# A change to a kernel

A Trainium2 kernel in raw Bass. Each change is traced through the code before it is run; then its result is given, and at the end why.

## The inputs

From the reference program:

~~~python
kernel_name = 'mk_vit_tower_d2_tok_img256_r4_a0c09e'
~~~

The reference program's inputs, by name, type and shape:

~~~text
x: float32 [8, 3, 128, 128]
L0_tok_Wp: float32 [768, 64]
L0_tok_bp: float32 [64]
L0_tok_W1: float32 [2, 64]
L0_tok_b1: float32 [64]
L0_tok_W2: float32 [64, 64]
L0_tok_b2: float32 [64]
L0_attn_Wq: float32 [512, 64]
L0_attn_Wk: float32 [64, 64]
L0_attn_Wv: float32 [64, 64]
L0_attn_Wo: float32 [64, 512]
L0_ffn_attention_mask: float32 [8, 1, 1, 1024]
L0_ffn_wr: float32 [64, 1]
L0_ffn_br: float32 [1]
L0_ffn_w1: float32 [64, 256]
L0_ffn_b1: float32 [256]
L0_ffn_w2: float32 [256, 64]
L0_ffn_b2: float32 [64]
L1_attn_edge_index: int32 [2, 16384]
L1_attn_edge_attr: float32 [16384, 3]
L1_attn_Wq: float32 [64, 64]
L1_attn_bq: float32 [64]
L1_attn_Wk: float32 [64, 64]
L1_attn_bk: float32 [64]
L1_attn_Wv: float32 [64, 64]
L1_attn_bv: float32 [64]
L1_attn_Wo: float32 [64, 64]
L1_attn_bo: float32 [64]
L1_attn_We: float32 [3, 8]
L1_attn_be: float32 [8]
L1_ffn_router_w: float32 [8, 64]
L1_ffn_w1: float32 [8, 64, 64]
L1_ffn_b1: float32 [8, 64]
L1_ffn_w2: float32 [8, 64, 64]
L1_ffn_b2: float32 [8, 64]
~~~

## The kernel

This version passes the check below. Parts that the changes do not touch are left out, as marked.

~~~python
import numpy as np
import concourse.bass as bass
from concourse import mybir
from contextlib import ExitStack
P = 128
BATCH, CH, SIDE, PATCH = 8, 3, 128, 16
NP = SIDE // PATCH
TOK = NP * NP
D = 64
HEADS = 8
HD = D // HEADS
EXPERTS = 8
HID = 4 * D
KX = CH * PATCH * PATCH // P
SC0 = 1.0 / float(np.sqrt(np.float32(8)))
SC0_INV = float(np.nextafter(np.float32(1) / np.float32(SC0), np.float32(4)))
FIELDS = {
    "wp": [("Wp", P, KX * D)],
    "pos": [("posW2", D + 2, D), ("posW1", 3, D), ("grid", 3, P)],
    "ident": [("ident", P, P)],
    "attn0": [("Wq0", P, 4 * D), ("Wk0", P, D), ("WoT", P, 4 * D), ("col_idx", P, 1), ("row_pow", P, 2)],
    "both": [("WvT", D, 2 * D), ("w1f", D, HID), ("wr", D, 1), ("Wq1", D, 2 * P), ("Wk1", D, 2 * P), ("Wv1", D, D)],
# ... lines 23 to 29 left out
TWICE = ("both",)
def width(group):
    return sum(n for _, _, n in FIELDS[group])
def vit_tower(nc, I, packs, out):
# ... lines 34 to 37 left out
    ALU = mybir.AluOpType
    ACT = mybir.ActivationFunctionType
    X = mybir.AxisListType.X
    NT = BATCH * TOK
    SLOTS = NT // P
    HALF = NT // 2
    EDGES = I["L1_attn_edge_index"].shape[1]
    ROWE = EDGES // P
    KSEL = max(1, TOK // 2) - 1
    EPS = 1e-5
    WARM = 12
    EXPO = 127
    ABSENT = D * EXPO
    ctx = ExitStack()
    with ctx:
        def sb(name, shape, dt=fp32):
            return ctx.enter_context(nc.sbuf_tensor(name, shape, dt))
        def sem(name):
            return ctx.enter_context(nc.semaphore(name))
        pack = {g: sb(f"pack_{g}", [P, width(g)]) for g in FIELDS}
        at = {}
# ... lines 59 to 72 left out
        WqP = at["Wq1"].rearrange("d (g n) -> d g n", g=2)
        WkP = at["Wk1"].rearrange("d (g n) -> d g n", g=2)
        Wv1, Wo1, bv_rep, bo_rep, WeB, bq1, bk1 = (at[n] for n in ("Wv1", "Wo1", "bv_rep", "bo_rep", "We", "bq1", "bk1"))
# ... lines 76 to 91 left out
        bq_scaled = sb("bq_scaled", [P, 2])
        G = sb("G", [P, HEADS, D])
# ... lines 94 to 110 left out
        xC = [sb(f"xC{i}", [P, HALF]) for i in range(3)]
# ... lines 112 to 132 left out
        WoS = sb("WoS", [P, SLOTS, HEADS, D])
        hid = sb("hid", [P, 2, NT])
        wdiag = sb("wdiag", [P, 4, TOK])
        wcol = sb("wcol", [P, 4])
        equal_h = sb("equal_h", [P, 4, TOK], bf16)
        tie_h = sb("tie_h", [P, 4, TOK], bf16)
        qT1 = sb("qT1", [P, 2, NT])
        kT1 = sb("kT1", [P, 2, NT])
        vB = sb("vB", [P, BATCH, 4, 2 * (HD + 1)])
        top1 = sb("top1", [P, SLOTS, HEADS])
        E1 = sb("E1", [P, SLOTS, HEADS, TOK])
        ET = sb("ET", [P, SLOTS, 4, P])
        rden = sb("rden", [P, SLOTS, HEADS])
        ctxn = sb("ctxn", [P, SLOTS, D])
        ctxT = sb("ctxT", [D, NT])
        lg = sb("lg", [P, SLOTS, EXPERTS])
        lgd = sb("lgd", [P, SLOTS, EXPERTS])
        lgt = sb("lgt", [P, SLOTS, EXPERTS])
        better = sb("better", [P, 3, SLOTS * EXPERTS, EXPERTS])
        erank = sb("erank", [P, SLOTS * EXPERTS])
        esel = sb("esel", [P, SLOTS, EXPERTS])
        esum = sb("esum", [P, SLOTS])
        mhalf = sb("mhalf", [P, SLOTS, EXPERTS])
        comb = sb("comb", [P, SLOTS, EXPERTS])
        combT = sb("combT", [EXPERTS, NT])
# ... lines 158 to 162 left out
        psum = ctx.enter_context(nc.psum_tensor("psum", [P, 8, 512], fp32))
        B = [psum[:, i, :] for i in range(8)]
# ... lines 165 to 167 left out
        in_attr, out_done = sem("in_attr"), sem("out_done")
        s_warm, const_half, const_edge, const_l1, const_moe = (sem(n) for n in
                                                               ("warm_ready", "const_half", "const_edge", "const_l1", "const_moe"))
        s_blk, s_centre, s_swap = sem("mean64_ready"), sem("centre_ready"), sem("swap_ready")
        s_posh, s_posh_ev, s_g, s_g_ev, s_bq = sem("posh_ps"), sem("posh_ready"), sem("g_ps"), sem("g_ready"), sem("bq_scaled")
        s_hot, s_expo, s_expo_ev = sem("onehot_ready"), sem("expo_ps"), sem("expo_read")
        s_key, s_keyT = sem("key_ready"), sem("keyT_ps")
        s_edge, s_attrT, s_attrT_ev = sem("edge_ready"), sem("attrT_ps"), sem("attrT_ready")
        s_eb, s_biasP, s_kb, s_kb_ev = sem("edgebias_ps"), sem("biasP_ready"), sem("kbias_ps"), sem("kbias_ready")
        s_emb = sem("emb_ps")
        s_h, s_hc, s_sq, s_var, s_lv, s_rs, s_x = (sem("h_ready"), sem("centred_ps"), sem("square_ready"), sem("variance_ps"),
# ... lines 179 to 181 left out
                                               sem("v0_ready"))
        s_sc0, s_mx0, s_sub0, s_exp0 = sem("scores0_ps"), sem("max0_done"), sem("shifted0_ps"), sem("exp0_done")
        s_sum0, s_rinv, s_wos, s_wosd = sem("sum0_done"), sem("rinv_ready"), sem("wos_ready"), sem("wos3_ready")
        s_m0, s_m0_ev, s_o0 = sem("mix0_ps"), sem("mix0_ready"), sem("attn0_ps")
        s_wr, s_hid, s_gelu, s_y = sem("weights_ps"), sem("hid_ps"), sem("gelu_ready"), sem("ffn_ps")
        s_cmp, s_rank, s_gate, s_yg, s_res = (sem("ahead_ready"), sem("rank_ps"), sem("gate_ready"), sem("gated_ready"),
                                              sem("residual_ready"))
        s_h2, s_hR = sem("h2_ready"), sem("h2_rows_ps")
        s_vec = sem("vector_step")
        s_q1, s_q1_ev, s_k1, s_k1_ev = sem("q1_ps"), sem("q1_ready"), sem("k1_ps"), sem("k1_ready")
        s_v1, s_v1_ev, s_h2b = sem("v1_ps"), sem("v1_ready"), sem("h2_bias_ready")
        s_sc1, s_mx1, s_sub1, s_exp1 = sem("scores1_ps"), sem("max1_done"), sem("shifted1"), sem("exp1_done")
        s_et, s_et_ev_a, s_et_ev_v, s_av = sem("ET_ps"), sem("ET_ready_act"), sem("ET_ready_dve"), sem("ctx_ps")
        s_ctx, s_ctxT, s_ctxT_ev, s_o1 = sem("ctx_ready"), sem("ctxT_ps"), sem("ctxT_ready"), sem("attn1_ps")
        s_h3, s_st, s_mv, s_v3, s_rstd = sem("h3_ready"), sem("stats_done"), sem("meanvar_done"), sem("var_ready"), sem("rstd_ready")
        s_xn, s_xt, s_xt_ev, s_res3 = sem("xn_ready"), sem("xT_ps"), sem("xT_ready"), sem("res3_ready")
        s_lg, s_lgd, s_lgt, s_comb = sem("logits_ps"), sem("logit_gap"), sem("logit_tanh"), sem("comb_ready")
        s_eh, s_eg, s_cr, s_gs = sem("expert_hid_ps"), sem("expert_gelu"), sem("comb_rep_ps"), sem("expert_scaled")
        s_ct, s_ct_ev, s_fin, s_out_v, s_out_a = sem("combT_ps"), sem("combT_ready"), sem("moe_ps"), sem("out_dve"), sem("out_act")
        s_c3, s_c3_ev = sem("comb3T_ps"), sem("comb3T_ready")
        C3 = B[3][0:3 * EXPERTS, 0:NT // 2].bitcast(bf16)
        block = ctx.enter_context(nc.Block())
        def bc(ap, axis, n):
            u = ap.unsqueeze(axis)
            shape = list(u.shape)
            shape[axis] = n
            return u.broadcast_to(shape)
        @block.sync
        def _(sp):
            def load(dst, src, s):
                sp.dma_start(dst, src).then_inc(s, 16)
# ... lines 213 to 228 left out
        def _(pool):
# ... lines 230 to 234 left out
            for c in range(2):
                half = slice(c * D, (c + 1) * D)
                gp.memset(mean64[half, half], 1.0 / D).then_inc(s_blk, 1)
                pool.wait_ge(s_blk, c + 2)
            gp.memset(eps[:, :], EPS).then_inc(s_blk, 1)
# ... lines 240 to 245 left out
            gp.tensor_copy(ident_h[:, :], ident).then_inc(const_moe, 1)
            gp.memset(ones_h[:, :], 1.0).then_inc(const_l1, 1)
            gp.memset(biasP[:, :, :], 0.0).then_inc(const_l1, 1)
            gp.memset(attr[:, :], 1.0).then_inc(const_l1, 1)
            gp.memset(vB[:, :, :, :], 0.0).then_inc(const_l1, 1)
            pool.wait_ge(const_l1, 4)
            for u in range(2):
                gp.memset(vB[u * TOK:(u + 1) * TOK, :, :, u * (HD + 1) + HD:u * (HD + 1) + HD + 1], 1.0).then_inc(const_l1, 1)
                pool.wait_ge(const_l1, 5 + u)
            def scaled_Wo(s):
                pool.wait_ge(s_rinv, s + 1)
                for u in range(1 if s == 3 else 0, 2):
                    gp.tensor_tensor(WoS[:, s, 4 * u:4 * u + 4, :].rearrange("p (b n) d -> p b n d", b=2),
                                     bc(WoT[:, 2 * u:2 * u + 2, :], 1, 2),
                                     bc(top0[:, 2, s, 4 * u:4 * u + 4].rearrange("p (b n) -> p b n", b=2), 3, D),
                                     ALU.mult).then_inc(s_wos, 1)
            scaled_Wo(0)
            scaled_Wo(1)
# ... lines 264 to 269 left out
            pool.wait_ge(s_x, 2)
            gp.tensor_tensor(resT[:, :], hT[1][:, :], xC[1][:, :], ALU.add).then_inc(s_res, 1)
            pool.wait_ge(in_moe, 16)
            gp.tensor_copy(sel3[:, :, :].rearrange("k q m -> k (q m)"), at["sel3"]).then_inc(const_moe, 1)
            pool.wait_ge(s_yg, 1)
            pool.wait_ge(s_res, 1)
            gp.tensor_tensor(hT[2][:, :], resT[:, :], yG[:, :], ALU.add).then_inc(s_h2, 1)
            pool.wait_ge(const_half, 1)
            for c in range(2):
# ... lines 279 to 281 left out
            for c in range(2):
                pool.wait_ge(s_xn, c + 1)
                sl = slice(2 * c, 2 * c + 2)
                gp.tensor_tensor(res3[:, sl, :], h3[:, sl, :], xn[:, sl, :], ALU.add).then_inc(s_res3, 1)
        @block.scalar
        def _(act):
            sc = nc.scalar
            act.dma_start(ids[:, :], I["L1_attn_edge_index"][1, :].rearrange("(p e) -> p e", p=P)).then_inc(in_ids, 16)
            act.dma_start(pack["pos"][0:D + 2, :], packs["pos"][0:D + 2, :]).then_inc(in_pos, 16)
            act.dma_start(Xt[:, :, 2:4, :], packs["x"][:, :, 2:4, :]).then_inc(in_x[1], 16)
            act.dma_start(pack["ident"][:, :], packs["ident"]).then_inc(in_ident, 16)
            sc.preload_act_table_set("natural_log_exp_and_others")
            def deviation(k):
                HC, V = ((B[1], B[2]), (B[7], B[0]), (B[0], B[1]))[k]
                act.wait_ge(s_hc, k + 1)
                sc.activation(sq[k][:, :], HC[:, 0:HALF], ACT.Square).then_inc(s_sq, 1)
                act.wait_ge(s_blk, 4)
                act.wait_ge(s_var, k + 1)
                sc.activation(lv[k][:, :], V[:, 0:HALF], ACT.Ln, bias=eps[:, 0:1]).then_inc(s_lv, 1)
                act.wait_ge(s_lv, k + 1)
                sc.activation(rs[k][:, :], lv[k][:, :], ACT.Exp, scale=-0.5).then_inc(s_rs, 1)
            act.wait_ge(s_posh, 1)
            sc.activation(posh[0:D, :], B[4][0:D, 0:P], ACT.Relu).then_inc(s_posh_ev, 1)
            act.wait_ge(s_emb, 1)
            sc.activation(hT[0][:, :], B[0][:, 0:HALF], ACT.Copy).then_inc(s_h, 1)
            deviation(0)
            for u in range(2):
                act.wait_ge(s_q0, 2 * u + 1)
                sc.activation(q0[:, 0, 2 * u:2 * u + 2, :], B[4 + u][:, :].rearrange("p (q t) -> p q t", q=2),
                              ACT.Copy).then_inc(s_q0_a, 1)
            act.wait_ge(s_v0, 1)
            sc.activation(v0[:, :, :], psum[:, 2:4, 0:HALF], ACT.Copy).then_inc(s_v0_ev, 1)
            def mixed(s):
                act.wait_ge(s_m0, s + 1)
                sc.activation(M0[:, s, :], B[2 * s][:, 0:D], ACT.Copy).then_inc(s_m0_ev, 1)
            for s in range(SLOTS):
                act.wait_ge(s_sub0, s + 1)
                sc.activation(E0[:, s, :, :].rearrange("p (m q) t -> p m (q t)", m=2), psum[:, 2 * s:2 * s + 2, 0:HALF],
                              ACT.Exp, scale=SC0).then_inc(s_exp0, 1)
                if s >= 2:
                    mixed(s - 2)
            mixed(2)
            mixed(3)
            act.wait_ge(in_mid, 16)
            sc.activation(bq_scaled[:, :], bq1, ACT.Copy, scale=SC0).then_inc(s_bq, 1)
            deviation(1)
            sc.preload_act_table(ACT.Gelu_apprx_tanh)
            for k in range(2):
                act.wait_ge(s_hid, k + 1)
                sc.activation(hid[:, k, :].rearrange("p (c t) -> p c t", c=2), psum[:, 2 * k:2 * k + 2, 0:HALF],
                              ACT.Gelu_apprx_tanh, bias=b1f[:, k:k + 1]).then_inc(s_gelu, 1)
            sc.preload_act_table_set("natural_log_exp_and_others")
            deviation(2)
            act.wait_ge(s_bq, 1)
            for c in range(2):
                act.wait_ge(s_q1, c + 1)
                for g in range(2):
                    sc.activation(qT1[:, g, c * HALF:(c + 1) * HALF], B[4 + 2 * c][:, g * HALF:(g + 1) * HALF],
                                  ACT.Identity, bias=bq_scaled[:, g:g + 1], scale=SC0).then_inc(s_q1_ev, 1)
            def exp1(s):
                act.wait_ge(s_sub1, s + 1)
                sc.activation(E1[:, s, :, :], E1[:, s, :, :], ACT.Exp).then_inc(s_exp1, 1)
            def et_copy(s):
                act.wait_ge(s_et, s + 1)
                bank = B[(2, 3, 6, 2)[s]]
                sc.activation(ET[:, s, :, :].rearrange("p q n -> p (q n)"), bank[:, :], ACT.Copy).then_inc(s_et_ev_a, 1)
            exp1(0)
            exp1(1)
            et_copy(0)
            et_copy(1)
            exp1(2)
            exp1(3)
            et_copy(2)
            sc.preload_act_table(ACT.Gelu)
            for c in range(2):
                act.wait_ge(s_ctxT, c + 1)
                bank = (B[7], B[0])[c]
                sc.activation(ctxT[:, c * HALF:(c + 1) * HALF], bank[0:D, 0:HALF], ACT.Copy).then_inc(s_ctxT_ev, 1)
            for c in range(2):
                act.wait_ge(s_xt, c + 1)
                sc.activation(xT[:, c * HALF:(c + 1) * HALF], B[c][0:D, 0:HALF], ACT.Copy).then_inc(s_xt_ev, 1)
            act.wait_ge(in_moe, 16)
            for q in range(4):
                if q == 2:
                    act.wait_ge(s_lgd, 1)
                    sc.activation(lgt[:, :, :], lgd[:, :, :], ACT.Tanh, scale=0.5).then_inc(s_lgt, 1)
                act.wait_ge(s_eh, q + 1)
                sc.activation(ge[:, q, :], B[4 + q][:, :], ACT.Gelu, bias=b1e[:, q:q + 1]).then_inc(s_eg, 1)
            act.wait_ge(s_ct, 1)
            sc.activation(combT[:, :], B[4][0:EXPERTS, :], ACT.Copy).then_inc(s_ct_ev, 1)
            act.wait_ge(s_fin, 1)
            act.wait_ge(s_out_v, 1)
            sc.activation(h4[:, 2:4, :].rearrange("p s d -> p (s d)"), B[5][:, P:2 * P], ACT.Copy).then_inc(s_out_a, 1)
        @block.vector
        def _(dve):
            ve = nc.vector
            step = [0]
            def link(ins):
                step[0] += 1
                ins.then_inc(s_vec, 1)
                dve.wait_ge(s_vec, step[0])
# ... lines 383 to 392 left out
            def hot(k):
                ve.tensor_tensor(onehot[:, 16 * k:16 * k + 16, :], bc(idb[:, k, :], 1, 16), iota16[:, :, :],
                                 ALU.is_equal).then_inc(s_hot, 1)
# ... lines 396 to 402 left out
            def normal(k):
                HC = (B[1], B[7], B[0])[k]
                dve.wait_ge(s_hc, k + 1)
                dve.wait_ge(s_rs, k + 1)
                ve.tensor_tensor(xC[k][:, :], HC[:, 0:HALF], rs[k][:, :], ALU.mult).then_inc(s_x, 1)
            dve.wait_ge(s_g, 1)
            ve.tensor_copy(G[:, 0:HEADS:2, :], B[6][:, 0:256].rearrange("p (q c) -> p q c", c=D)).then_inc(s_g_ev, 1)
# ... lines 410 to 419 left out
            def softmax0_max(s):
                S = psum[:, 2 * s:2 * s + 2, 0:HALF].rearrange("p m (q t) -> p m q t", t=TOK)
                dve.wait_ge(s_sc0, s + 1)
                ve.tensor_reduce(top0[:, 0, s, :].rearrange("p (m q) -> p m q", m=2), S, X, ALU.max,
                                 negate=True).then_inc(s_mx0, 1)
            def softmax0_sum(s):
                dve.wait_ge(s_exp0, s + 1)
                ve.tensor_reduce(top0[:, 1, s, :], E0[:, s, :, :], X, ALU.add).then_inc(s_sum0, 1)
                dve.wait_ge(s_sum0, s + 1)
                ve.reciprocal(top0[:, 2, s, :], top0[:, 1, s, :]).then_inc(s_rinv, 1)
# ... lines 430 to 435 left out
            link(ve.tensor_tensor(last[:, 2, :], last[:, 1, :], expo[:, :, 0], ALU.max))
            ve.tensor_scalar(last[:, 0, :], last[:, 2, :], float(D), col_idx, ALU.mult, ALU.add).then_inc(s_key, 1)
            softmax0_max(2)
            softmax0_sum(0)
# ... lines 440 to 449 left out
            ve.tensor_tensor(WoS[:, 3, 0:4, :].rearrange("p (b n) d -> p b n d", b=2),
                             bc(WoT[:, 0:2, :], 1, 2),
                             bc(top0[:, 2, 3, 0:4].rearrange("p (b n) -> p b n", b=2), 3, D),
                             ALU.mult).then_inc(s_wosd, 1)
            dve.wait_ge(s_h, 1)
            dve.wait_ge(s_o0, 4)
            for b in range(2):
                old, new = (h.rearrange("p (j b n) -> p j b n", j=2, n=TOK)[:, :, b, :] for h in (hT[0], hT[1]))
                ins = ve.tensor_tensor(new, old, B[1 + 4 * b][:, 0:P].rearrange("p (j n) -> p j n", j=2), ALU.add)
            ins.then_inc(s_h, 1)
            normal(1)
# ... lines 461 to 463 left out
            dve.wait_ge(in_mid, 16)
            link(ve.tensor_scalar(wB[:, :, :].rearrange("p b n -> p (b n)"), B[4][:, 0:HALF], br, None, ALU.add))
            link(ve.tensor_tensor(wdiag[:, :, :], wB[:, :, :], bc(eye2, 1, 4), ALU.mult))
            link(ve.tensor_reduce(wcol[:, :], wdiag[:, :, :], X, ALU.add))
            ve.tensor_tensor(ahead_h[:, :, :], wB[:, :, :], bc(wcol[:, :], 2, TOK), ALU.is_gt).then_inc(s_cmp, 1)
            link(ve.tensor_tensor(equal_h[:, :, :], wB[:, :, :], bc(wcol[:, :], 2, TOK), ALU.is_equal))
            ve.tensor_tensor(tie_h[:, :, :], equal_h[:, :, :], bc(earlier, 1, 4), ALU.mult).then_inc(s_cmp, 1)
            dve.wait_ge(s_rank, 1)
            ve.scalar_tensor_tensor(gateB[:, :], B[5][:, 0:HALF], float(TOK - 1 - KSEL), wB[:, :, :].rearrange("p b n -> p (b n)"),
                                    ALU.is_gt, ALU.mult).then_inc(s_gate, 1)
            dve.wait_ge(s_gate, 1)
            dve.wait_ge(s_y, 1)
            ve.tensor_tensor(yG[:, :], B[6][:, 0:HALF], gateB[:, :], ALU.mult).then_inc(s_yg, 1)
            dve.wait_ge(s_eb, 1)
            dve.wait_ge(const_l1, 2)
            ve.tensor_scalar(biasP[:, :, :].rearrange("j g (h k) -> j g h k", h=4)[:, :, :, HD:HD + 1].rearrange("j g h k -> j g (h k)"),
                             B[7][0:TOK, D:D + HEADS].rearrange("j (g h) -> j g h", g=2), edge[:, 1:2], None, ALU.mult).then_inc(s_biasP, 1)
            normal(2)
            dve.wait_ge(s_kb, 1)
            for g in range(2):
                ins = ve.tensor_scalar(kbias[:, g, :], B[7][:, g * TOK:(g + 1) * TOK], bk1[:, g:g + 1],
                                       None, ALU.add)
            ins.then_inc(s_kb_ev, 1)
            dve.wait_ge(s_kb_ev, 1)
            for c in range(2):
                dve.wait_ge(s_k1, c + 1)
                for g in range(2):
                    ve.tensor_tensor(kT1[:, g, c * HALF:(c + 1) * HALF].rearrange("p (b n) -> p b n", n=TOK),
                                     B[5 + 2 * c][:, g * HALF:(g + 1) * HALF].rearrange("p (b n) -> p b n", n=TOK),
                                     bc(kbias[:, g, :], 1, 4), ALU.add).then_inc(s_k1_ev, 1)
            dve.wait_ge(const_l1, 6)
            def softmax1_shift(s):
                c, j = s // 2, s % 2
                S = psum[:, 4 * c:4 * c + 4, j * P:(j + 1) * P].rearrange("p q (g t) -> p q g t", t=TOK)
                top = top1[:, s, :].rearrange("p (q g) -> p q g", g=2)
                dve.wait_ge(s_sc1, c + 1)
                ve.tensor_reduce(top, S, X, ALU.max).then_inc(s_mx1, 1)
                dve.wait_ge(s_mx1, s + 1)
                ve.tensor_tensor(E1[:, s, :, :].rearrange("p (q g) t -> p q g t", g=2), S, bc(top, 3, TOK),
                                 ALU.subtract).then_inc(s_sub1, 1)
            for s in range(SLOTS):
                softmax1_shift(s)
            dve.wait_ge(s_v1, 2)
            for u in range(2):
                half = slice(u * TOK, (u + 1) * TOK)
                ins = ve.tensor_tensor(vB[half, :, :, u * (HD + 1):u * (HD + 1) + HD].rearrange("p (c b) q k -> p c b q k", c=2),
                                       psum[half, 0:2, 0:HALF].rearrange("p c (b q k) -> p c b q k", b=4, k=HD)[:, :, :, 4 * u:4 * u + 4, :],
                                       bc(bc(bv_rep[half, :].rearrange("p (q k) -> p q k", k=HD)[:, 4 * u:4 * u + 4, :], 1, 4), 1, 2),
                                       ALU.add)
            ins.then_inc(s_v1_ev, 1)
            dve.wait_ge(s_et, 4)
            ve.tensor_copy(ET[:, 3, :, :].rearrange("p q n -> p (q n)"), B[2][:, :]).then_inc(s_et_ev_v, 1)
            for c in range(2):
                sl = slice(2 * c, 2 * c + 2)
                C = (B[4], B[5])[c][:, 0:2 * HEADS * (HD + 1)].rearrange("p (s q k) -> p s q k", s=2, k=HD + 1)
                dve.wait_ge(s_av, c + 1)
                link(ve.reciprocal(rden[:, sl, :], C[:, :, :, HD]))
                for g in range(2):
                    ins = ve.tensor_tensor(ctxn[:, sl, 32 * g:32 * g + 32].rearrange("p s (q k) -> p s q k", k=HD),
                                           C[:, :, g:HEADS:2, 0:HD], bc(rden[:, sl, g:HEADS:2], 3, HD), ALU.mult)
                ins.then_inc(s_ctx, 1)
            dve.wait_ge(s_hR, 1)
            ve.tensor_tensor(res2[:, :, :].rearrange("p (c j) d -> p c j d", c=2),
                             B[6][:, 0:HALF].rearrange("p (j c d) -> p c j d", j=2, c=2),
                             bc(bc(bo_rep, 1, 2), 1, 2), ALU.add).then_inc(s_h2b, 1)
            def ln_norm(c):
                dve.wait_ge(s_rstd, c + 1)
                for s in (2 * c, 2 * c + 1):
                    ins = ve.tensor_scalar(xn[:, s, :], h3[:, s, :], mv[:, s, 0:1], rstd[:, s:s + 1], ALU.subtract, ALU.mult)
                ins.then_inc(s_xn, 1)
            for c in range(2):
                sl = slice(2 * c, 2 * c + 2)
                dve.wait_ge(s_o1, c + 1)
                dve.wait_ge(s_h2b, 1)
                ve.tensor_tensor(h3[:, sl, :], res2[:, sl, :], (B[1], B[2])[c][:, 0:P].rearrange("p (s d) -> p s d", s=2),
                                 ALU.add).then_inc(s_h3, 1)
                dve.wait_ge(s_h3, c + 1)
                for s in (2 * c, 2 * c + 1):
# ... lines 542 to 545 left out
                dve.wait_ge(s_mv, 2 * c + 2)
                ve.tensor_scalar(var[:, 2 * c:2 * c + 2], mv[:, 2 * c:2 * c + 2, 1], EPS, None, ALU.add).then_inc(s_v3, 1)
            ln_norm(0)
            ln_norm(1)
            dve.wait_ge(s_lg, 1)
            link(ve.tensor_copy(lg[:, :, :].rearrange("p s e -> p (s e)"), B[3][:, 0:SLOTS * EXPERTS]))
            dve.wait_ge(in_moe, 16)
            other = bc(lg[:, :, :], 2, EXPERTS)
            own = bc(lg[:, :, :], 3, EXPERTS)
            bt = [better[:, n, :, :].rearrange("p (s e) f -> p s e f", e=EXPERTS) for n in range(3)]
            link(ve.tensor_tensor(bt[0], other, own, ALU.is_equal))
            link(ve.tensor_tensor(bt[1], bt[0], bc(earlier8, 1, SLOTS), ALU.mult))
            link(ve.tensor_tensor(bt[2], other, own, ALU.is_gt))
            link(ve.tensor_tensor(bt[0], bt[1], bt[2], ALU.add))
# ... lines 560 to 567 left out
            dve.wait_ge(s_lgt, 1)
            ve.scalar_tensor_tensor(comb[:, :, :], lgt[:, :, :], 1.0, mhalf[:, :, :], ALU.add, ALU.mult).then_inc(s_comb, 1)
            ve.scalar_tensor_tensor(comb3[:, :, 0, :], lgt[:, :, :], 1.0, mhalf[:, :, :], ALU.add, ALU.mult).then_inc(s_comb, 1)
            dve.wait_ge(s_comb, 2)
            link(ve.tensor_tensor(comb3[:, :, 1, :], comb[:, :, :], comb3[:, :, 0, :], ALU.subtract))
# ... lines 573 to 576 left out
            for q in range(4):
                dve.wait_ge(s_eg, q + 1)
                dve.wait_ge(s_cr, q + 1)
                ve.tensor_tensor(gs[:, q, :], ge[:, q, :], (B[2], B[1], B[0], B[3])[q][:, :], ALU.mult).then_inc(s_gs, 1)
            dve.wait_ge(s_fin, 1)
            ve.tensor_copy(h4[:, 0:2, :].rearrange("p s d -> p (s d)"), B[5][:, 0:P]).then_inc(s_out_v, 1)
        @block.tensor
        def _(pe):
            mm = nc.tensor.matmul
            rows = [slice(c * D, (c + 1) * D) for c in range(2)]
            def tr(o, i, n):
                return nc.tensor.transpose(o, i, ident[0:n, 0:n])
            def keep_clock(bank, n):
                for _ in range(n):
                    mm(B[bank][:, :], lhsT=warm[:, 0:P], rhs=warm[:, :], start=True, stop=True)
# ... lines 592 to 594 left out
            def embed(i):
                pe.wait_ge(in_x[i], 16)
                for q in range(2 * i, 2 * i + 2):
                    for c in range(2):
                        mm(B[0][rows[c], 0:HALF], lhsT=Wp[:, q, :], rhs=Xt[:, c, q, :], start=(q == 0), stop=False)
# ... lines 600 to 612 left out
            def last_rows(k):
                pe.wait_ge(s_hot, k + 1)
                pe.wait_ge(const_edge, 2)
                for j in range(16 * k, 16 * k + 16):
                    ins = mm(B[0][:, 2 * j:2 * j + 2], lhsT=onehot[:, j, :], rhs=row_pow[:, :], start=True, stop=True)
                ins.then_inc(s_expo, 1)
# ... lines 619 to 633 left out
            pe.wait_ge(s_x, 1)
            mm(B[1][:, 0:HALF], lhsT=swap[:, :], rhs=xC[0][:, :], start=True, stop=True).then_inc(s_xs, 1)
            pe.wait_ge(s_g_ev, 2)
            for u in range(2):
# ... lines 638 to 665 left out
            def shift0(s):
                pe.wait_ge(s_mx0, s + 1)
                for m in range(2):
                    ins = mm(B[2 * s + m][:, 0:HALF], lhsT=ident, rhs=bc(top0[:, 0, s, 4 * m:4 * m + 4], 2, TOK),
                             start=False, stop=True, skip_group_check=True)
                ins.then_inc(s_sub0, 1)
# ... lines 672 to 685 left out
            def out0(s):
                c, j = s // 2, s % 2
                pe.wait_ge(s_m0_ev, s + 1)
                pe.wait_ge(s_v0_ev, 1)
                pe.wait_ge(s_exp0, 3)
                for b in range(2):
                    tok = slice((2 * j + b) * TOK, (2 * j + b + 1) * TOK)
                    ins = mm(B[1 + 4 * b][rows[c], j * TOK:(j + 1) * TOK], lhsT=M0[rows[b], s, :], rhs=v0[rows[b], c, tok],
                             start=True, stop=True)
                ins.then_inc(s_o0, 1)
# ... lines 696 to 709 left out
            pe.wait_ge(s_exp0, 2)
            tr(B[3][0:TOK, 0:P], last[:, 0, :], P).then_inc(s_keyT, 1)
            mix0(0)
            out0(0)
# ... lines 714 to 726 left out
            pe.wait_ge(in_mid, 16)
            keep_clock(2, 5)
            pe.wait_ge(s_edge, 1)
            pe.wait_ge(s_x, 2)
            for k in range(2):
                for c in range(2):
                    ins = mm(B[2 * k + c][:, 0:HALF], lhsT=w1f[rows[c], k * P:(k + 1) * P],
                             rhs=xC[1][rows[c], :], start=True, stop=True)
                ins.then_inc(s_hid, 1)
                if k == 0:
                    for c in range(2):
                        ins = mm(B[4][rows[c], 0:HALF], lhsT=wr[rows[c], :].broadcast_to([D, D]), rhs=xC[1][rows[c], :],
                                 start=True, stop=True)
                    ins.then_inc(s_wr, 1)
            pe.wait_ge(in_attr, 16)
            pe.wait_ge(const_l1, 3)
            tr(B[7][0:4, 0:TOK], attr[:, :], TOK).then_inc(s_attrT, 1)
            for c in range(2):
                mm(B[6][rows[c], 0:HALF], lhsT=b2f, rhs=bc(ones_row, 1, 2), start=True, stop=False)
            pe.wait_ge(s_attrT_ev, 1)
            mm(B[7][0:TOK, D:D + HEADS], lhsT=attrT[:, :], rhs=WeB, start=True, stop=True).then_inc(s_eb, 1)
            keep_clock(5, 4)
            for k in range(2):
                pe.wait_ge(s_gelu, k + 1)
                for c in range(2):
                    ins = mm(B[6][rows[c], 0:HALF], lhsT=w2f[:, k, :], rhs=hid[:, k, c * HALF:(c + 1) * HALF], start=False,
                             stop=(k == 1))
            ins.then_inc(s_y, 1)
            pe.wait_ge(const_l1, 1)
            for n, bits in enumerate((ahead_h, tie_h)):
                pe.wait_ge(s_cmp, n + 1)
                for c in range(2):
                    ins = mm(B[5][rows[c], 0:HALF], lhsT=ones_h[rows[c], :], rhs=bits[rows[c], :, :].rearrange("p b n -> p (b n)"),
                             start=(n == 0), stop=(n == 1))
            ins.then_inc(s_rank, 1)
            pe.wait_ge(s_res, 1)
            mm(B[0][:, 0:HALF], lhsT=centre[:, :], rhs=resT[:, :], start=True, stop=False)
            keep_clock(4, 3)
            pe.wait_ge(s_yg, 1)
            mm(B[0][:, 0:HALF], lhsT=centre[:, :], rhs=yG[:, :], start=False, stop=True).then_inc(s_hc, 1)
            pe.wait_ge(s_biasP, 1)
            for g in range(2):
                ins = mm(B[7][:, g * TOK:(g + 1) * TOK], lhsT=biasP[:, g, :], rhs=ident[0:TOK, 0:TOK],
                         start=True, stop=True)
            ins.then_inc(s_kb, 1)
            pe.wait_ge(s_sq, 3)
            mm(B[1][:, 0:HALF], lhsT=mean64[:, :], rhs=sq[2][:, :], start=True, stop=True).then_inc(s_var, 1)
            keep_clock(4, 5)
            pe.wait_ge(s_x, 3)
            for W, first, done in ((WqP, 4, s_q1), (WkP, 5, s_k1)):
                if first == 5:
                    pe.wait_ge(s_kb_ev, 1)
                for g in range(2):
                    for c in range(2):
                        ins = mm(B[first + 2 * c][:, g * HALF:(g + 1) * HALF], lhsT=W[rows[c], g, :], rhs=xC[2][rows[c], :],
                                 start=True, stop=True)
                        if g == 1:
                            ins.then_inc(done, 1)
            def scores1(c):
                pe.wait_ge(s_q1_ev, 2 * c + 2)
                pe.wait_ge(s_k1_ev, 2 * c + 2)
                for j in range(2):
                    for g in range(2):
                        col = (2 * j + g) * TOK
                        for hh in range(4):
                            rows_ = slice(32 * hh, 32 * hh + HD + 1)
                            for b in range(2):
                                tok = c * HALF + j * P + b * TOK
                                ins = mm(B[4 * c + hh][b * D:(b + 1) * D, col:col + TOK], lhsT=qT1[rows_, g, tok:tok + TOK],
                                         rhs=kT1[rows_, g, tok:tok + TOK], start=True, stop=True)
                ins.then_inc(s_sc1, 1)
            def values1(c):
                pe.wait_ge(s_sub1, 2)
                for b in range(4):
                    for u in range(2):
                        ins = mm(B[c][rows[u], b * D:(b + 1) * D], lhsT=xC[2][rows[c], b * TOK:(b + 1) * TOK],
                                 rhs=Wv1[rows[c], :], start=True, stop=True)
                ins.then_inc(s_v1, 1)
            def probsT(s):
                pe.wait_ge(s_exp1, s + 1)
                bank = B[(2, 3, 6, 2)[s]]
                for q in range(4):
                    ins = tr(bank[:, q * P:(q + 1) * P], E1[:, s, 2 * q:2 * q + 2, :], P)
                ins.then_inc(s_et, 1)
            def context(c):
                for j in range(2):
                    s = 2 * c + j
                    if s < 3:
                        pe.wait_ge(s_et_ev_a, s + 1)
                    else:
                        pe.wait_ge(s_et_ev_v, 1)
                    for q in range(4):
                        for b in range(2):
                            col = (j * 4 + q) * 2 * (HD + 1)
                            ins = mm((B[4], B[5])[c][b * D:(b + 1) * D, col:col + 2 * (HD + 1)],
                                     lhsT=ET[:, s, q, b * TOK:(b + 1) * TOK], rhs=vB[:, 2 * s + b, q, :], start=True, stop=True)
                ins.then_inc(s_av, 1)
            scores1(0)
            pe.wait_ge(s_k1_ev, 4)
            keep_clock(4, 8)
            scores1(1)
            values1(0)
            values1(1)
            probsT(0)
            probsT(1)
            pe.wait_ge(s_sub1, 4)
            keep_clock(7, 4)
            probsT(2)
            pe.wait_ge(s_v1_ev, 1)
            context(0)
            keep_clock(7, 3)
            probsT(3)
            context(1)
            pe.wait_ge(s_h2, 1)
            for j in range(2):
                ins = tr(B[6][:, j * P:(j + 1) * P], hT[2][:, j * P:(j + 1) * P], P)
            ins.then_inc(s_hR, 1)
            keep_clock(3, 5)
            for c in range(2):
                pe.wait_ge(s_ctx, c + 1)
                for j in range(2):
                    ins = tr((B[7], B[0])[c][0:D, j * P:(j + 1) * P], ctxn[:, 2 * c + j, :], P)
                ins.then_inc(s_ctxT, 1)
            for c in range(2):
                pe.wait_ge(s_ctxT_ev, c + 1)
                for j in range(2):
                    s = 2 * c + j
                    ins = mm((B[1], B[2])[c][:, j * D:(j + 1) * D], lhsT=ctxT[:, s * P:(s + 1) * P], rhs=Wo1,
                             start=True, stop=True)
                ins.then_inc(s_o1, 1)
            pe.wait_ge(s_ctxT_ev, 2)
            keep_clock(0, 11)
            for c in range(2):
                pe.wait_ge(s_xn, c + 1)
                for j in range(2):
                    ins = tr(B[c][0:D, j * P:(j + 1) * P], xn[:, 2 * c + j, :], P)
                ins.then_inc(s_xt, 1)
                if c == 0:
                    pe.wait_ge(s_h3, 1)
                    keep_clock(1, 3)
            pe.wait_ge(s_h3, 2)
            keep_clock(2, 3)
            pe.wait_ge(in_moe, 16)
            pe.wait_ge(s_xt_ev, 2)
# ... lines 871 to 879 left out
            F = B[5]
# ... lines 881 to 906 left out
_OUTS = [((8, 64, 64), 'float32')]
def kernel(**inputs):
# ... lines 909 to 913 left out
    I = {name: _np.asarray(value) for name, value in inputs.items()}
    f4 = _np.float32
    def blocks(a, axis):
        a = _np.moveaxis(a, axis, -1)
        o = _np.zeros(a.shape[:-1] + (2, 4, 32), f4)
        o[..., :HD] = a.reshape(a.shape[:-1] + (2, 4, HD))
        return o.reshape(a.shape[:-1] + (2, P))
    n = _np.arange(NP, dtype=f4) / f4(NP - 1)
    t = _np.arange(P) % TOK
    grid = _np.stack([_np.tile(_np.repeat(n, NP), 2), _np.tile(_np.tile(n, NP), 2), _np.ones(P, f4)])
# ... lines 924 to 933 left out
    sel3[_np.arange(3 * EXPERTS), _np.tile(e8, 3)] = 1
# ... lines 935 to 977 left out
        for name, rows, cols in parts:
# ... lines 979 to 985 left out
    for name in list(arrays):
        a = arrays.pop(name)
        arrays[f"in_{name}_dram"] = a
        packs[name] = nc.dram_tensor(f"in_{name}_dram", a.shape, _mybir.dt.from_np(a.dtype), kind="ExternalInput").ap()
    args = {}
    for name in ("L1_attn_edge_index", "L1_attn_edge_attr"):
        a = _np.ascontiguousarray(I[name])
        arrays[f"in_{name}_dram"] = a
        args[name] = nc.dram_tensor(f"in_{name}_dram", a.shape, _mybir.dt.from_np(a.dtype), kind="ExternalInput").ap()
    outs = []
    for i, (shape, dtype) in enumerate(_OUTS):
        dt = _mybir.dt.from_np(_np.dtype(dtype))
        outs.append(nc.dram_tensor(f"out_{i}_dram", shape, dt, kind="ExternalOutput").ap())
# ... lines 999 to 1002 left out
~~~

## The check

Each version is built for the chip and then run in the instruction-level simulator with its race detector on. The run must end, and the outputs must be finite and agree with the reference within bounds. A version can fail by a data race, a semaphore race, a deadlock, NaN or inf, wrong values, a read of memory that it has not written, or a refusal by the build. The simulator fills memory that was never written with NaN and refuses most reads of bytes that still belong to an earlier tile.

## Change 1, to the kernel above

~~~diff
--- before.py
+++ after.py
@@ -142,6 +142,8 @@
         top1 = sb("top1", [P, SLOTS, HEADS])
         E1 = sb("E1", [P, SLOTS, HEADS, TOK])
         ET = sb("ET", [P, SLOTS, 4, P])
+        bvT = sb("bvT", [D, P])
+        bo_all = sb("bo_all", [P, D])
         rden = sb("rden", [P, SLOTS, HEADS])
         ctxn = sb("ctxn", [P, SLOTS, D])
         ctxT = sb("ctxT", [D, NT])
@@ -191,6 +193,9 @@
         s_q1, s_q1_ev, s_k1, s_k1_ev = sem("q1_ps"), sem("q1_ready"), sem("k1_ps"), sem("k1_ready")
         s_v1, s_v1_ev, s_h2b = sem("v1_ps"), sem("v1_ready"), sem("h2_bias_ready")
         s_sc1, s_mx1, s_sub1, s_exp1 = sem("scores1_ps"), sem("max1_done"), sem("shifted1"), sem("exp1_done")
+        s_q1_v, s_bv, s_bv_ev, s_bo, s_bo_ev = (sem("q1_ready_dve"), sem("bvT_ps"), sem("bvT_ready"), sem("bias_out_ps"),
+                                                 sem("bias_out_ready"))
+        s_v1_a = sem("v1_ready_act")
         s_et, s_et_ev_a, s_et_ev_v, s_av = sem("ET_ps"), sem("ET_ready_act"), sem("ET_ready_dve"), sem("ctx_ps")
         s_ctx, s_ctxT, s_ctxT_ev, s_o1 = sem("ctx_ready"), sem("ctxT_ps"), sem("ctxT_ready"), sem("attn1_ps")
         s_h3, s_st, s_mv, s_v3, s_rstd = sem("h3_ready"), sem("stats_done"), sem("meanvar_done"), sem("var_ready"), sem("rstd_ready")
@@ -330,26 +335,32 @@
                 act.wait_ge(s_hid, k + 1)
                 sc.activation(hid[:, k, :].rearrange("p (c t) -> p c t", c=2), psum[:, 2 * k:2 * k + 2, 0:HALF],
                               ACT.Gelu_apprx_tanh, bias=b1f[:, k:k + 1]).then_inc(s_gelu, 1)
+            act.wait_ge(s_bv, 1)
+            sc.activation(bvT[:, :], B[5][0:D, HALF:HALF + P], ACT.Copy).then_inc(s_bv_ev, 1)
             sc.preload_act_table_set("natural_log_exp_and_others")
             deviation(2)
             act.wait_ge(s_bq, 1)
-            for c in range(2):
-                act.wait_ge(s_q1, c + 1)
-                for g in range(2):
-                    sc.activation(qT1[:, g, c * HALF:(c + 1) * HALF], B[4 + 2 * c][:, g * HALF:(g + 1) * HALF],
-                                  ACT.Identity, bias=bq_scaled[:, g:g + 1], scale=SC0).then_inc(s_q1_ev, 1)
+            for c, g, ready in ((0, 0, 1), (1, 0, 4), (1, 1, 4)):
+                act.wait_ge(s_q1, ready)
+                sc.activation(qT1[:, g, c * HALF:(c + 1) * HALF], B[4 + 2 * c][:, g * HALF:(g + 1) * HALF],
+                              ACT.Identity, bias=bq_scaled[:, g:g + 1], scale=SC0).then_inc(s_q1_ev, 1)
             def exp1(s):
                 act.wait_ge(s_sub1, s + 1)
                 sc.activation(E1[:, s, :, :], E1[:, s, :, :], ACT.Exp).then_inc(s_exp1, 1)
             def et_copy(s):
                 act.wait_ge(s_et, s + 1)
-                bank = B[(2, 3, 6, 2)[s]]
+                bank = B[2 + s % 2]
                 sc.activation(ET[:, s, :, :].rearrange("p q n -> p (q n)"), bank[:, :], ACT.Copy).then_inc(s_et_ev_a, 1)
             exp1(0)
             exp1(1)
             et_copy(0)
+            exp1(2)
             et_copy(1)
-            exp1(2)
+            act.wait_ge(s_v1, 2)
+            act.wait_ge(const_l1, 6)
+            sc.activation(vB[0:TOK, :, :, 0:HD].rearrange("p (c b) q k -> p c b q k", c=2),
+                          psum[0:TOK, 0:2, 0:HALF].rearrange("p c (b q k) -> p c b q k", b=4, k=HD)[:, :, :, 0:4, :],
+                          ACT.Copy).then_inc(s_v1_a, 1)
             exp1(3)
             et_copy(2)
             sc.preload_act_table(ACT.Gelu)
@@ -480,13 +491,20 @@
                              B[7][0:TOK, D:D + HEADS].rearrange("j (g h) -> j g h", g=2), edge[:, 1:2], None, ALU.mult).then_inc(s_biasP, 1)
             normal(2)
             dve.wait_ge(s_kb, 1)
+            dve.wait_ge(s_bo, 1)
+            ve.tensor_tensor(bo_all[:, :], bo_rep, B[4][:, HALF:HALF + D], ALU.add).then_inc(s_bo_ev, 1)
             for g in range(2):
                 ins = ve.tensor_scalar(kbias[:, g, :], B[7][:, g * TOK:(g + 1) * TOK], bk1[:, g:g + 1],
                                        None, ALU.add)
             ins.then_inc(s_kb_ev, 1)
             dve.wait_ge(s_kb_ev, 1)
             for c in range(2):
-                dve.wait_ge(s_k1, c + 1)
+                dve.wait_ge(s_k1, c + 3)
+                if c == 1:
+                    dve.wait_ge(s_q1, 3)
+                    dve.wait_ge(s_bq, 1)
+                    ve.tensor_scalar(qT1[:, 1, 0:HALF], B[3][:, 0:HALF], SC0, bq_scaled[:, 1:2], ALU.mult,
+                                     ALU.add).then_inc(s_q1_v, 1)
                 for g in range(2):
                     ve.tensor_tensor(kT1[:, g, c * HALF:(c + 1) * HALF].rearrange("p (b n) -> p b n", n=TOK),
                                      B[5 + 2 * c][:, g * HALF:(g + 1) * HALF].rearrange("p (b n) -> p b n", n=TOK),
@@ -504,15 +522,10 @@
             for s in range(SLOTS):
                 softmax1_shift(s)
             dve.wait_ge(s_v1, 2)
-            for u in range(2):
-                half = slice(u * TOK, (u + 1) * TOK)
-                ins = ve.tensor_tensor(vB[half, :, :, u * (HD + 1):u * (HD + 1) + HD].rearrange("p (c b) q k -> p c b q k", c=2),
-                                       psum[half, 0:2, 0:HALF].rearrange("p c (b q k) -> p c b q k", b=4, k=HD)[:, :, :, 4 * u:4 * u + 4, :],
-                                       bc(bc(bv_rep[half, :].rearrange("p (q k) -> p q k", k=HD)[:, 4 * u:4 * u + 4, :], 1, 4), 1, 2),
-                                       ALU.add)
-            ins.then_inc(s_v1_ev, 1)
+            ve.tensor_copy(vB[TOK:P, :, :, HD + 1:2 * HD + 1].rearrange("p (c b) q k -> p c b q k", c=2),
+                           psum[TOK:P, 0:2, 0:HALF].rearrange("p c (b q k) -> p c b q k", b=4, k=HD)[:, :, :, 4:8, :]).then_inc(s_v1_ev, 1)
             dve.wait_ge(s_et, 4)
-            ve.tensor_copy(ET[:, 3, :, :].rearrange("p q n -> p (q n)"), B[2][:, :]).then_inc(s_et_ev_v, 1)
+            ve.tensor_copy(ET[:, 3, :, :].rearrange("p q n -> p (q n)"), B[3][:, :]).then_inc(s_et_ev_v, 1)
             for c in range(2):
                 sl = slice(2 * c, 2 * c + 2)
                 C = (B[4], B[5])[c][:, 0:2 * HEADS * (HD + 1)].rearrange("p (s q k) -> p s q k", s=2, k=HD + 1)
@@ -523,9 +536,10 @@
                                            C[:, :, g:HEADS:2, 0:HD], bc(rden[:, sl, g:HEADS:2], 3, HD), ALU.mult)
                 ins.then_inc(s_ctx, 1)
             dve.wait_ge(s_hR, 1)
+            dve.wait_ge(s_bo_ev, 1)
             ve.tensor_tensor(res2[:, :, :].rearrange("p (c j) d -> p c j d", c=2),
                              B[6][:, 0:HALF].rearrange("p (j c d) -> p c j d", j=2, c=2),
-                             bc(bc(bo_rep, 1, 2), 1, 2), ALU.add).then_inc(s_h2b, 1)
+                             bc(bc(bo_all[:, :], 1, 2), 1, 2), ALU.add).then_inc(s_h2b, 1)
             def ln_norm(c):
                 dve.wait_ge(s_rstd, c + 1)
                 for s in (2 * c, 2 * c + 1):
@@ -752,6 +766,8 @@
                     ins = mm(B[6][rows[c], 0:HALF], lhsT=w2f[:, k, :], rhs=hid[:, k, c * HALF:(c + 1) * HALF], start=False,
                              stop=(k == 1))
             ins.then_inc(s_y, 1)
+            tr(B[5][0:D, HALF:HALF + P], bv_rep, P).then_inc(s_bv, 1)
+            pe.wait_ge(s_bv_ev, 1)
             pe.wait_ge(const_l1, 1)
             for n, bits in enumerate((ahead_h, tie_h)):
                 pe.wait_ge(s_cmp, n + 1)
@@ -759,9 +775,10 @@
                     ins = mm(B[5][rows[c], 0:HALF], lhsT=ones_h[rows[c], :], rhs=bits[rows[c], :, :].rearrange("p b n -> p (b n)"),
                              start=(n == 0), stop=(n == 1))
             ins.then_inc(s_rank, 1)
+            mm(B[4][:, HALF:HALF + D], lhsT=bvT[:, :], rhs=Wo1, start=True, stop=True).then_inc(s_bo, 1)
             pe.wait_ge(s_res, 1)
             mm(B[0][:, 0:HALF], lhsT=centre[:, :], rhs=resT[:, :], start=True, stop=False)
-            keep_clock(4, 3)
+            keep_clock(2, 3)
             pe.wait_ge(s_yg, 1)
             mm(B[0][:, 0:HALF], lhsT=centre[:, :], rhs=yG[:, :], start=False, stop=True).then_inc(s_hc, 1)
             pe.wait_ge(s_biasP, 1)
@@ -771,19 +788,19 @@
             ins.then_inc(s_kb, 1)
             pe.wait_ge(s_sq, 3)
             mm(B[1][:, 0:HALF], lhsT=mean64[:, :], rhs=sq[2][:, :], start=True, stop=True).then_inc(s_var, 1)
-            keep_clock(4, 5)
+            keep_clock(2, 5)
             pe.wait_ge(s_x, 3)
-            for W, first, done in ((WqP, 4, s_q1), (WkP, 5, s_k1)):
-                if first == 5:
-                    pe.wait_ge(s_kb_ev, 1)
+            pe.wait_ge(s_bo_ev, 1)
+            pe.wait_ge(s_kb_ev, 1)
+            for W, first, done in ((WkP, 5, s_k1), (WqP, 4, s_q1)):
                 for g in range(2):
                     for c in range(2):
-                        ins = mm(B[first + 2 * c][:, g * HALF:(g + 1) * HALF], lhsT=W[rows[c], g, :], rhs=xC[2][rows[c], :],
-                                 start=True, stop=True)
-                        if g == 1:
-                            ins.then_inc(done, 1)
+                        bank, at = (3, 0) if first == 4 and c == 0 and g == 1 else (first + 2 * c, g * HALF)
+                        mm(B[bank][:, at:at + HALF], lhsT=W[rows[c], g, :], rhs=xC[2][rows[c], :],
+                           start=True, stop=True).then_inc(done, 1)
             def scores1(c):
-                pe.wait_ge(s_q1_ev, 2 * c + 2)
+                pe.wait_ge(s_q1_ev, 2 * c + 1)
+                pe.wait_ge(s_q1_v, 1)
                 pe.wait_ge(s_k1_ev, 2 * c + 2)
                 for j in range(2):
                     for g in range(2):
@@ -804,7 +821,9 @@
                 ins.then_inc(s_v1, 1)
             def probsT(s):
                 pe.wait_ge(s_exp1, s + 1)
-                bank = B[(2, 3, 6, 2)[s]]
+                bank = B[2 + s % 2]
+                if s >= 2:
+                    pe.wait_ge(s_et_ev_a, s - 1)
                 for q in range(4):
                     ins = tr(bank[:, q * P:(q + 1) * P], E1[:, s, 2 * q:2 * q + 2, :], P)
                 ins.then_inc(s_et, 1)
@@ -822,20 +841,19 @@
                                      lhsT=ET[:, s, q, b * TOK:(b + 1) * TOK], rhs=vB[:, 2 * s + b, q, :], start=True, stop=True)
                 ins.then_inc(s_av, 1)
             scores1(0)
-            pe.wait_ge(s_k1_ev, 4)
-            keep_clock(4, 8)
             scores1(1)
+            pe.wait_ge(s_sub1, 2)
+            keep_clock(3, 4)
+            probsT(0)
             values1(0)
             values1(1)
-            probsT(0)
             probsT(1)
+            probsT(2)
+            probsT(3)
             pe.wait_ge(s_sub1, 4)
-            keep_clock(7, 4)
-            probsT(2)
+            pe.wait_ge(s_v1_a, 1)
             pe.wait_ge(s_v1_ev, 1)
             context(0)
-            keep_clock(7, 3)
-            probsT(3)
             context(1)
             pe.wait_ge(s_h2, 1)
             for j in range(2):
~~~

### Trace

1. The hunks, in order.
 - SBUF: `bvT` [64,128] and `bo_all` [128,64] are added.
 - Semaphores: `s_q1_v`, `s_bv`, `s_bv_ev`, `s_bo`, `s_bo_ev`, `s_v1_a`.
 - ACT: a copy B[5][0:64,256:384] to `bvT`; three `qT1` pieces instead of four; transposed banks become `B[2 + s % 2]`; `exp1(2)` moves ahead of `et_copy(1)`; a copy of half of `vB`.
 - DVE: `bo_all`; waits `c + 3` on `s_k1`; one `qT1` piece from B[3]; the other half of `vB` without bias; `ET` slot 3 from B[3]; `res2` uses `bo_all`.
 - PE: a transpose of `bv_rep`, a product into B[4][:,256:320], keep_clock banks 4 to 2, K before Q with one increment per matmul, new waits in `scores1` and `probsT`, and a reordered attention tail.

2. Space and names. Growth is 512 + 256 bytes per partition, and six semaphores. Both are small. In PE, `bank, at = ...` makes `at` local to that function, hiding the dictionary. The printed tensor block reads the dictionary nowhere; its left-out lines are not judged. In the new loop `at` is assigned before `at:at + HALF`.

3. Bias algebra. Old: `vB` held v + bv. The context is divided by the sum taken from the ones columns, so bv passes through exactly once. Then ctx·Wo1 + bo equals ctx'·Wo1 + (bv·Wo1 + bo). `bvT` is the transpose of replicated rows, so all 128 columns equal bv; `lhsT=bvT`, `rhs=Wo1` contracts 64 and yields bv·Wo1 on all 128 partitions. The value is preserved up to rounding.

4. Are the operands loaded? The PE passed `pe.wait_ge(in_mid, 16)` and `in_attr` before the new transpose. The old `Wo1` read on PE came with no input wait printed after these until `in_moe`, which followed it. `bv_rep` and `bo_rep` were read by DVE after `in_mid` and before its `in_moe` wait. The new reads lie behind the same loads.

5. B[5] and `bvT`. The transpose follows `keep_clock(5, 4)` on the PE, whose matmuls complete in order. ACT waits `s_bv` 1, copies, increments `s_bv_ev`; PE waits for that before the rank matmuls write B[5]. DVE reads B[5] only after `s_rank`. The earlier DVE read for `hT[1]` precedes `s_x` 2, which PE has passed. Could ACT's wait make a cycle? The transpose needs `s_gelu` 2, issued before the ACT wait, so it proceeds. Copy to SBUF from fp32 PSUM is legal for ACT.

6. B[4] and `bo_all`. The product into B[4] comes after `s_cmp` 2; DVE's read of B[4] for `wB` was linked before `s_cmp` 1. DVE reads B[4][:,256:320] after `s_bo`. Keep_clock no longer writes B[4], and PE waits `s_bo_ev` 1 before the Q matmul writes it. DVE reaches `bo_all` after `normal(2)`, whose inputs come before that PE wait, so neither blocks the other. One PSUM input and one SBUF input: legal.

7. Bank 2 as the new clock bank. Its last reader is the gelu for k=0 and k=1 range banks 0..3; PE has waited `s_gelu` 2. `deviation(2)` reads B[0] and B[1]. Free.

8. K and Q counts. K order: g0c0 to B[5], g0c1 to B[7], g1c0 to B[5], g1c1 to B[7]; `s_k1` runs 1,2,3,4. DVE c=0 waits 3: both B[5] halves are done, and the remaining K matmul goes to B[7]. c=1 waits 4. Q: g0c0 to B[4] at 1, g0c1 to B[6] at 2, g1c0 to B[3] at 3, g1c1 to B[6] at 4. ACT reads B[4] at 1 and B[6] at 4; DVE reads B[3] at 3. No reader meets an unfinished writer on its bank. `s_kb_ev` now covers the whole block, so B[7]'s `kbias` reads are finished. B[6] was read for `yG` before `s_yg`; B[3]'s gelu reads are finished.

9. The DVE piece: `B[3]*SC0 + bq_scaled[:,1:2]`, with `s_bq` waited. It is the same formula as ACT's. An immediate with a pointer scalar is legal. It fills `qT1[:,1,0:256]`, the piece ACT dropped; the other three are (0,0), (1,0), (1,1). All four are covered.

10. `scores1(0)` writes banks 0..3 after `s_q1_ev` 1, `s_q1_v` 1, `s_k1_ev` 2. B[3] is released by `s_q1_v`. It reads qT1 g0 (ACT's first), g1 (DVE), kT1 c=0. `scores1(1)` writes 4..7 after `s_q1_ev` 3 and `s_k1_ev` 4: B[4], B[6], B[5], B[7] all read. The removed `s_k1_ev` 4 wait is contained here.

11. The tail. `s_sub1` 2 frees banks 0..3, then keep_clock writes B[3], `probsT(0)` B[2], `values1` B[0], B[1]. `probsT(1)` writes B[3]. `probsT(2)` rewrites B[2] after `s_et_ev_a` 1, meaning `et_copy(0)`. `probsT(3)` rewrites B[3] after 2, meaning `et_copy(1)`. DVE reads B[3] at `s_et` 4; ACT reads B[2] at 3. PE's later keep_clock(3) follows `context(1)`, which waits `s_et_ev_v`; the output product into B[2] follows `s_et_ev_a` 3. Banks 4 and 5 are taken by `context` after `s_sub1` 4.

12. Is there a cycle? ACT: exp0, exp1, copy0, exp2, copy1, `vB`, exp3, copy2. PE: T0, V0, V1, T1, T2, T3. T1 needs exp1; copy1 needs T1; T2 needs exp2 and copy0; `vB` needs V1, already issued; T3 needs exp3 and copy1. DVE's shifts need only the scores. Every need points backwards: no deadlock.

13. The `vB` split. ACT reads banks 0 and 1 on partitions 0..63, DVE on 64..127, possibly at once. The Trainium skill's PSUM page says accesses in different quadrants of one bank run clean; 0..63 and 64..127 share none. Destinations: columns 0:8 with heads 0:4, and 9:17 with heads 4:8, as before; ones stay at 8 and 17. ACT waits `const_l1` 6, DVE already did. PE waits both `s_v1_a` and `s_v1_ev` before `context(0)`. The patterns fold: output (c b) is one step, and input (q k) is one run of 32.

14. Semaphores: each new one has one incrementing engine, with waits at values reached in order. `res2` waits `s_bo_ev`. `ctxT` into B[0] comes after `s_ctx`, past the `vB` reads.

15. Weighing: no fault was found. The riskiest access is the reuse of B[3] for a Q piece, then scores, then two transposes; `pe.wait_ge(s_q1_v, 1)`, the `s_sub1` 2 wait and `pe.wait_ge(s_et_ev_a, s - 1)` close it. The forecast is a pass, with the unseen lines as the remaining risk.

Verdict before the run: it passes the check (chance of passing: 88 in 100).

### Result

The version passed the check. It also gave the right result on a Trainium2 chip.

## Why change 1 passed

A near version deadlocked:

~~~text
DeadlockException: Deadlock detected!
simulate(): machine quiescent with 28 timeline(s) still parked — deadlock:
  core 0 I-117: parked on SemWait { wait: SyncWait { sync_type: semaphore, id: 204, ant_name: Some("var_ready"), wait_mode: sem_ge_imm, wait_value: Some(1), wait_reg: None }, receive_overhead_ns: 35 }
  core 0 I-193: parked on SemWait { wait: SyncWait { sync_type: semaphore, id: 176, ant_name: Some("q1_ps"), wait_mode: sem_ge_imm, wait_value: Some(4), wait_reg: None }, receive_overhead_ns: 8 }
[cut]
~~~

From that version to this one:

~~~diff
--- before.py
+++ after.py
@@ -341,9 +341,8 @@
             deviation(2)
             act.wait_ge(s_bq, 1)
-            for c in range(2):
-                act.wait_ge(s_q1, 2 * c + 2)
-                for g in range(2):
-                    sc.activation(qT1[:, g, c * HALF:(c + 1) * HALF], B[4 + 2 * c][:, g * HALF:(g + 1) * HALF],
-                                  ACT.Identity, bias=bq_scaled[:, g:g + 1], scale=SC0).then_inc(s_q1_ev, 1)
+            for c, g, ready in ((0, 0, 1), (1, 0, 4), (1, 1, 4)):
+                act.wait_ge(s_q1, ready)
+                sc.activation(qT1[:, g, c * HALF:(c + 1) * HALF], B[4 + 2 * c][:, g * HALF:(g + 1) * HALF],
+                              ACT.Identity, bias=bq_scaled[:, g:g + 1], scale=SC0).then_inc(s_q1_ev, 1)
             def exp1(s):
                 act.wait_ge(s_sub1, s + 1)
@@ -501,5 +500,10 @@
             dve.wait_ge(s_kb_ev, 1)
             for c in range(2):
-                dve.wait_ge(s_k1, c + 1)
+                dve.wait_ge(s_k1, c + 3)
+                if c == 1:
+                    dve.wait_ge(s_q1, 3)
+                    dve.wait_ge(s_bq, 1)
+                    ve.tensor_scalar(qT1[:, 1, 0:HALF], B[3][:, 0:HALF], SC0, bq_scaled[:, 1:2], ALU.mult,
+                                     ALU.add).then_inc(s_q1_v, 1)
                 for g in range(2):
                     ve.tensor_tensor(kT1[:, g, c * HALF:(c + 1) * HALF].rearrange("p (b n) -> p b n", n=TOK),
@@ -792,10 +796,10 @@
                 for g in range(2):
                     for c in range(2):
-                        ins = mm(B[first + 2 * c][:, g * HALF:(g + 1) * HALF], lhsT=W[rows[c], g, :], rhs=xC[2][rows[c], :],
-                                 start=True, stop=True)
-                        if g == 1:
-                            ins.then_inc(done, 1)
+                        bank, at = (3, 0) if first == 4 and c == 0 and g == 1 else (first + 2 * c, g * HALF)
+                        mm(B[bank][:, at:at + HALF], lhsT=W[rows[c], g, :], rhs=xC[2][rows[c], :],
+                           start=True, stop=True).then_inc(done, 1)
             def scores1(c):
-                pe.wait_ge(s_q1_ev, 2 * c + 2)
+                pe.wait_ge(s_q1_ev, 2 * c + 1)
+                pe.wait_ge(s_q1_v, 1)
                 pe.wait_ge(s_k1_ev, 2 * c + 2)
                 for j in range(2):
~~~

The riskiest spot is the count on `s_q1`: a wait may not ask for more increments than the Q matmuls give. In the near version `ins.then_inc(done, 1)` stood under `if g == 1`, so two of the four Q matmuls raised `s_q1` and it ended at 2. ACT waited `2 * c + 2`: 2 for c=0, which is met, then 4 for c=1, which nothing can meet. The message shows this: I-193 parked on `q1_ps`, wait_value 4. With only two increments of `s_q1_ev`, `scores1(1)`, which waited `2 * c + 2` = 4, could not start. I-117, parked on `var_ready`, is likely downstream; its waiter is not printed.

In the passing version every matmul carries `.then_inc(done, 1)`, so `s_q1` and `s_k1` each reach 4. ACT's 1, 4, 4 and DVE's 3 on `s_q1`, and DVE's 3 and 4 on `s_k1`, are all reachable. Matmul order makes each count name a finished piece: 1 is B[4], 3 is B[3], 4 is B[6]. ACT gives three `s_q1_ev`, and `scores1` asks for 1 and 3; the fourth piece comes under `s_q1_v`. The rule, that a wait on a semaphore raised by 1 at a time needs as many increments as its value, is read from the code, and the message shows the breach.

The trace in hindsight. The forecast was right. Step 8 decided it: it recounted `s_q1` as 1, 2, 3, 4 and matched each wait to a bank; steps 9 and 10 finished the count with `s_q1_ev` 1 and 3 and `s_q1_v` 1.

Step 12 is loose where it says the shifts "need only the scores": they also stand behind `dve.wait_ge(const_l1, 6)` and wait on `s_mx1`. Neither adds a cycle.

Step 4 rested on left-out loads, inferring arrival of `Wo1` and `bv_rep` from the absence of later waits; step 2 left open whether an unprinted PE line reads the dictionary `at`. The pass settles both for the simulator, and the chip run gave the right result.

To carry over. When a change moves a semaphore increment into or out of a loop condition, or renumbers its waits, count the increments over the whole loop and check that every wait value is reached and that its count names the matmul whose bank is read.
